# A change to a kernel

A Trainium2 kernel in raw Bass. Each change is traced through the code before it is run; then its result is given, and at the end why.

## The inputs

The reference program's inputs, by name, type and shape:

~~~text
x: float32 [50000, 64]
src: int32 [50000]
dst: int32 [50000]
edge_attr_64: float32 [50000, 64]
edge_weight: float32 [50000]
L0_gnn_W: float32 [6, 64, 64]
L0_gnn_bias: float32 [64]
L1_gnn_W1_w: float32 [64, 64]
L1_gnn_W1_b: float32 [64]
L1_gnn_W2_w: float32 [64, 64]
L1_gnn_W2_b: float32 [64]
L1_gnn_Watt_w: float32 [64, 64]
L1_gnn_Watt_b: float32 [64]
~~~

## The kernel

This version passes the check below. Parts that the changes do not touch are left out, as marked.

~~~python
from contextlib import ExitStack
import concourse.bass as bass
from concourse import mybir
from concourse.alu_op_type import AluOpType as ALU
ACT = mybir.ActivationFunctionType
AX = mybir.AxisListType
F32 = mybir.dt.float32
F16 = mybir.dt.float16
I32 = mybir.dt.int32
P = 128
D = 64
N_NODES = 50000
NT = 392
ROWS = P * NT
T = 14
NC = NT // T
PAIR = 2 * D
PAIRS = T // 2
CW = T * D
FIX = ROWS
EMPTY = ROWS + P
TROWS = ROWS + 2 * P
# ... lines 23 to 25 left out
ROUND = 1.5 * 2.0 ** 23
BIG = 1e30
ORDER = 5
# ... lines 29 to 37 stand in the diff
            step(2 * i + (lo + j), (lo + j) % 2, i + (lo + j) // 2)
def one(c, step):
    step(c, c % 2, c // 2)
def build(nc, x, src, dst, dst_next, edge_w, edge_attr, W, b0, W1, b1, W2, b2, Wa, ba, out, stop=None):
    with ExitStack() as ctx:
        def sb(name, shape, dt=F32):
            return ctx.enter_context(nc.sbuf_tensor(name, shape, dt))
        def ps(name, shape, dt=F32):
            return ctx.enter_context(nc.psum_tensor(name, shape, dt))
        def sem(name):
            return ctx.enter_context(nc.semaphore(name))
# ... lines 49 to 52 left out
        yn_table = dram("yn_table", (TROWS, 2 * D))
# ... lines 54 to 59 left out
        node_pt, xz_pt, htd_pt, yn_pt = by_part(node_rows), by_part(src_xz), by_part(htd_table), by_part(yn_table)
        y_pt = by_part(y_table)
        tab_pt = [by_part(t) for t in tables]
        src_i = sb("src_i", [P, NT], I32)
        dst_i = sb("dst_i", [P, NT], I32)
# ... lines 65 to 71 stand in the diff
        last_first = sb("last_first", [P, NT])
        tmp = sb("tmp", [P, NT])
        hi = sb("hi", [P, NT])
        lo = sb("lo", [P, NT])
        incl = sb("incl", [P, NT])
        rep_i = sb("rep_i", [P, NT], I32)
        reps_i = sb("reps_i", [P, NT], I32)
        ident = sb("ident", [P, P])
        ones = sb("ones", [P, P])
        below = sb("below", [P, P])
        above = sb("above", [P, P])
# ... lines 83 to 94 stand in the diff
        carry_to = sb("carry_to", [P, P])
        v_from = sb("v_from", [P, P])
        ends_in = sb("ends_in", [P, 1])
        small = sb("small", [P, 8])
# ... lines 99 to 112 stand in the diff
        yall = sb("yall", [P, NT * D])
        early = [NT * D]
        def early_room(n):
# ... lines 116 to 118 left out
        iota_h = early_room(NT // 2).bitcast(F16)
# ... lines 120 to 127 left out
        def room(n):
            spare[0] += n
            return yall[:, spare[0] - n:spare[0]]
# ... lines 131 to 134 left out
        thb = room(2 * CW).rearrange("p (b c) -> p b c", b=2)
        ob = room(2 * CW).rearrange("p (b c) -> p b c", b=2)
        spb = room(2 * T * PAIR).rearrange("p (b t d) -> p b t d", b=2, t=T)
        m_all = room(NT + 1)
        den_all = room(NT + 1)
# ... lines 140 to 149 stand in the diff
        psC = ps("psC", [P, 2 * KB])
# ... lines 151 to 156 stand in the diff
            return bass.ds(c * T, T)
        s_turn = sem("sp_turns")
# ... lines 159 to 174 left out
        s_rowx = sem("row_x_rep_set")
        s_row = sem("row_chunk_stored")
        s_rowfree = sem("row_slot_free")
        s_node = sem("node_rows_ready")
# ... lines 179 to 181 left out
        s_linu = sem("linear_used")
        s_started = sem("gathers_started")
# ... lines 184 to 190 stand in the diff
        s_scp = sem("product_transpose_copied")
        s_ymm = sem("y_part_made")
        s_yadd = sem("y_part_added")
        s_tst = sem("table_chunk_stored")
        s_tfree = sem("table_slot_free")
# ... lines 196 to 217 left out
        s_ht = sem("target_rows_stored")
# ... lines 219 to 223 left out
        s_d = sem("score_steps")
# ... lines 225 to 227 left out
        s_nbst = sem("neighbour_sum_stored")
        s_nbfree = sem("neighbour_slot_free")
# ... lines 230 to 235 stand in the diff
        s_utr = sem("update_transposed")
        s_ucp = sem("update_transpose_copied")
# ... lines 238 to 245 left out
        def _(sp):
# ... lines 247 to 258 left out
            for j, b in enumerate((b0, ba, b1, b2)):
                sp.dma_start(brow[:, j, :], b.rearrange("(a d) -> a d", a=1)).then_inc(s_wload, 16)
# ... lines 261 to 263 left out
            sp.dma_start(yn_table[EMPTY:EMPTY + P, :], zrow[:]).then_inc(s_zero, 16)
            def load_x(c, b, n):
# ... lines 266 to 269 left out
                sp.dma_start(rows3(xbuf[:, b, :]), x_pt[:, cols(c), :]).then_inc(s_xin[b], 16)
            def store_row(c, b, n):
                sp.wait_ge(s_rowx, 3 * (c + 1))
                sp.sem_inc(s_turn)
                sp.wait_ge(s_linu, c + 2)
                sp.dma_start(node_pt[:, cols(c), :], gat[:, b]).then_inc(s_row, 16)
# ... lines 276 to 286 left out
            sp.sem_inc(s_node)
            for k in range(1, ORDER + 1):
                g0 = (k - 1) * NC
                def load(c, b, n):
                    if k >= 3:
                        if not isinstance(c, int):
                            sp.wait_ge(s_sub, (k - 3) * NC + c - 1)
                        elif k > 3:
                            sp.wait_ge(s_sub, (k - 3) * NC - 1 + c)
                            sp.sem_inc(s_turn)
# ... lines 297 to 311 stand in the diff
                        sp.sem_inc(s_xzfree)
                    if k < ORDER:
                        sp.wait_ge(s_tst, (g0 + c + 1) * 16)
                        sp.sem_inc(s_tfree)
                    else:
                        sp.wait_ge(s_yadd, g0 + c + 3)
                        sp.dma_start(yn_pt[:, cols(c), 0:D], rows3(yall[:, bass.ds(c * CW, CW)])).then_inc(s_yst, 16)
                        sp.dma_start(y_pt[:, cols(c), :], rows3(yall[:, bass.ds(c * CW, CW)])).then_inc(s_yst, 16)
                def step(c, b, n):
                    store(c, b, n)
                    load(c + 2, b, n + 1)
# ... lines 323 to 327 left out
                if k < ORDER:
# ... lines 329 to 331 left out
                    sp.wait_ge(s_zero, 16 * (ORDER + 1))
                    sp.sem_inc(s_pass)
            sp.wait_ge(s_fixv, 3 * ORDER)
            sp.dma_start(yn_table[FIX:FIX + P, 0:D], yfix[:, 0:D]).then_inc(s_fixst, 16)
            sp.dma_start(y_table[FIX:FIX + P, :], yfix[:, 0:D]).then_inc(s_fixst, 16)
            sp.wait_ge(s_fixst, (ORDER + 1) * 16)
            sp.wait_ge(s_yst, NC * 32)
            sp.wait_ge(s_zero, 16 * (ORDER + 1))
# ... lines 340 to 344 left out
                return
            sp.sem_inc(s_htfree, 2)
# ... lines 347 to 353 stand in the diff
            def load_xz(c, b, n):
                if not isinstance(c, int):
                    sp.wait_ge(s_x1, NC + c - 1)
                    sp.sem_inc(s_turn)
                sp.dma_start(xzb[:, b], xz_pt[:, cols(c), :]).then_inc(s_nl[b], 16)
            def load_edges(c, b, n):
                if not isinstance(c, int):
                    sp.wait_ge(s_linu, 2 * NC + c)
                    sp.sem_inc(s_turn)
                sp.dma_start(rows3(erb[:, b, :]), er_pt[:, cols(c), :]).then_inc(s_ld[b], 16)
# ... lines 364 to 366 left out
                sp.dma_start(rows3(htb[:, b, :]), htd_pt[:, cols(c), :]).then_inc(s_lh[b], 16)
            def store_neighbours(c, b, n):
                sp.wait_ge(s_nb, c + 1)
                sp.sem_inc(s_turn)
                sp.dma_start(yn_pt[:, cols(c), D:PAIR], rows3(sout[:, b, :])).then_inc(s_nbst, 16)
                sp.wait_ge(s_nbst, (c + 1) * 16)
                sp.sem_inc(s_nbfree)
# ... lines 374 to 377 left out
            sp.sem_inc(s_nbfree, 2)
# ... lines 379 to 386 left out
            sp.wait_ge(s_fin, N_FIN)
            sp.dma_start(yn_table[FIX:FIX + P, D:PAIR], yfix[:, D:PAIR]).then_inc(s_fixst, 16)
# ... lines 389 to 411 left out
        def _(pool):
# ... lines 413 to 430 left out
            def row_parts(c, b, n):
# ... lines 432 to 438 left out
                g.tensor_copy(gat[:, b, :, RH:RH + D], rows3(hbuf[:, b, :])).then_inc(s_rowx, 1)
            steps(pool, 0, NC, row_parts)
            pool.wait_ge(s_node, 1)
            def gathers(g0, width, table, indices, freed, at=lambda c: c):
                def chunk(c, b, n):
                    freed(c)
                    pool.sem_inc(s_started)
                    g.tensor_copy(idx[:, b, :], indices[:, cols(at(c))]).then_inc(s_idx, 1)
                    pool.wait_ge(s_idx, g0 + c + 1)
# ... lines 448 to 470 left out
            def freed_targets(c):
                if isinstance(c, int):
                    pool.wait_ge(s_gread, ORDER * NC + c - 1)
                else:
                    pool.wait_ge(s_x1, c - 1)
            gathers(ORDER * NC, ROW, node_rows, dst_i, freed_targets, at=lambda c: (NC - 1) - c)
            def freed_sources(c):
# ... lines 478 to 483 stand in the diff
                else:
                    pool.wait_ge(s_sp, 2 * (c - 1))
            pool.wait_ge(s_yn, 1)
            gathers((ORDER + 2) * NC, PAIR, yn_table, rep_i, freed_nodes)
        @block.scalar
        def _(act):
            a = nc.scalar
            def square(c, b, n):
                act.wait_ge(s_xc, c + 1)
                a.activation(sq[:, b, :], hbuf[:, b, :], ACT.Square).then_inc(s_sq, 1)
            def node_tail(c, b, n):
# ... lines 495 to 498 left out
                a.copy(hT[:], psC[:, 0:CW]).then_inc(s_bcp, 1)
                act.wait_ge(s_lin, c + 1)
                act.wait_ge(s_rowfree, c + 1)
                a.copy(gat[:, b, :, RZ:RZ + D], rows3(psD[:, 0:CW])).then_inc(s_linu, 1)
# ... lines 503 to 506 left out
            act.sem_inc(s_linu)
            one(0, square)
            one(0, node_step)
            steps(act, 1, NC - 1, node_step)
# ... lines 511 to 520 stand in the diff
                return
            def copy_x1(seq, b):
                act.wait_ge(s_ftr, seq + 1)
                a.copy(xT[:], psA[:, 0:CW]).then_inc(s_fcp, 1)
            def squares(seq, b):
                act.wait_ge(s_cen, seq + 1)
                a.activation(sq[:, b, :], psB[:, 0:CW], ACT.Square).then_inc(s_sq, 1)
            def deviations(seq, b):
                act.wait_ge(s_var, NC + seq + 1)
                a.activation(stat[:, b, 3, :], stat[:, b, 2, :], ACT.Sqrt, bias=eps_c[:], scale=1.0 / D
                             ).then_inc(s_sd, 1)
            def copy_h(seq, b):
                act.wait_ge(s_btr, NC + seq + 1)
                a.copy(hT[:], psC[:, 0:CW]).then_inc(s_bcp, 1)
            def target_tail(c, b, n):
                deviations(c, b)
            def target_out(c, b, n):
# ... lines 538 to 544 stand in the diff
                squares(c + 1, 1 - b)
                target_out(c, b, n)
            copy_x1(0, 0)
# ... lines 548 to 557 left out
            def tanh(c, b):
                act.wait_ge(s_linu, 2 * NC + c + 2)
                a.activation(thb[:, b, :], ub[:, b, :], ACT.Tanh).then_inc(s_th, 1)
# ... lines 561 to 566 stand in the diff
                source_front(c + 1, 1 - b)
                tanh(c, b)
            source_front(0, 0)
            one(0, source_step)
            steps(act, 1, NC - 1, source_step)
# ... lines 572 to 574 left out
            act.wait_ge(s_fin, F_MAX)
            a.activation(wts, masked, ACT.Exp, bias=fz[:, 3:4]).then_inc(s_fina, 1)
            a.activation(fz[:, 4:5], fz[:, 0:1], ACT.Exp, bias=fz[:, 3:4]).then_inc(s_fina, 1)
            def update_out(c, b, n):
                for q in range(2):
                    act.wait_ge(s_utr, 2 * c + q + 1)
                    a.copy(hT[:], psC[:, 0:CW]).then_inc(s_ucp, 1)
                act.wait_ge(s_lin, 3 * NC + c + 1)
                a.mul(ob[:, b, :], psD[:, 0:CW], 0.2).then_inc(s_slope, 1)
# ... lines 584 to 595 left out
        def _(pe):
            m = nc.tensor
            pe.wait_ge(s_const, N_CONST)
            pe.wait_ge(s_prep, N_IOTA)
# ... lines 600 to 605 left out
            m.matmul(psA[:, 0:NT], zeros_h, iota_h, start=False, stop=True).then_inc(s_count, 1)
            pe.wait_ge(s_prep, N_CUM)
            m.matmul(psB[:, 0:1], below[:], incl[:, NT - 1:NT], start=True, stop=True).then_inc(s_pe0, 1)
            pe.wait_ge(s_prep, N_DIAG1)
            m.matmul(psD[:, 0:P], ones[:], diag[:], start=True, stop=True).then_inc(s_pe0, 1)
            pe.wait_ge(s_prep, N_DIAG2)
            m.matmul(psD[:, KB:KB + P], ones[:], diag[:], start=True, stop=True).then_inc(s_pe0, 1)
            pe.wait_ge(s_wload, 16 * N_WLOAD)
            m.transpose(psC[:, 0:P], wa_raw, ident[:]).then_inc(s_pe0, 1)
            m.transpose(psC[:, P:P + D], w12_raw, ident[0:D, 0:D]).then_inc(s_pe0, 1)
            pe.wait_ge(s_prep, N_PREP)
            def bias_rows(ps_, j, stop=False):
# ... lines 618 to 624 stand in the diff
                    i_ = m.transpose(psC[:, j * P:(j + 1) * P], hbuf[:, b, j * P:(j + 1) * P], ident[:])
                i_.then_inc(s_btr, 1)
                pe.wait_ge(s_linu, c + 1)
                bias_rows(psD, 0)
                pe.wait_ge(s_bcp, c + 1)
                for j in range(PAIRS):
                    i_ = m.matmul(psD[:, j * P:(j + 1) * P], hT[:, j * P:(j + 1) * P], wmix[:, 0, :],
                                  start=False, stop=(j % 4 == 3 or j == PAIRS - 1))
                i_.then_inc(s_lin, 1)
            steps(pe, 0, NC, linear_h)
            for k in range(1, ORDER + 1):
# ... lines 636 to 648 stand in the diff
                    part = (psB, psD)[b]
                    for j in range(PAIRS):
                        i_ = m.matmul(part[:, j * P:(j + 1) * P], xT[:, j * P:(j + 1) * P], wmix[:, k, :],
# ... lines 652 to 659 stand in the diff
                pe.wait_ge(s_fixa, k)
                m.matmul(psC[:, 2 * P:3 * P], fixT[:], wmix[:, k, :], start=True, stop=True
# ... lines 662 to 664 left out
            pe.wait_ge(s_fixv, 3 * ORDER)
            m.matmul(psC[:, 0:D], v_from[:], yfix[:, 0:D], start=True, stop=True).then_inc(s_vin, 1)
            def front_transpose(seq, b):
                pe.wait_ge(s_x1, seq + 1)
                for j in range(PAIRS):
                    i_ = m.transpose(psA[:, j * P:(j + 1) * P], xbuf[:, b, j * P:(j + 1) * P], ident[:])
                i_.then_inc(s_ftr, 1)
            def front_center(seq, b):
                pe.wait_ge(s_fcp, seq + 1)
                pe.wait_ge(s_h, NC + seq)
                for j in range(PAIRS):
                    i_ = m.matmul(psB[:, j * P:(j + 1) * P], xT[:, j * P:(j + 1) * P], center[:],
                                  start=True, stop=True)
                i_.then_inc(s_cen, 1)
            def attention_map(seq, b):
                pe.wait_ge(s_h, NC + seq + 1)
                for j in range(PAIRS):
                    i_ = m.transpose(psC[:, j * P:(j + 1) * P], hbuf[:, b, j * P:(j + 1) * P], ident[:])
                i_.then_inc(s_btr, 1)
                pe.wait_ge(s_linu, NC + seq + 1)
                bias_rows(psD, 1)
                pe.wait_ge(s_bcp, NC + seq + 1)
                for j in range(PAIRS):
                    i_ = m.matmul(psD[:, j * P:(j + 1) * P], hT[:, j * P:(j + 1) * P], watt[:],
                                  start=False, stop=(j % 4 == 3 or j == PAIRS - 1))
                i_.then_inc(s_lin, 1)
# ... lines 691 to 712 left out
            def update_map(c, b):
# ... lines 714 to 716 left out
                for q in range(2):
                    for j in range(PAIRS):
                        i_ = m.transpose(psC[:, j * P:(j + 1) * P], spb[:, b, q * PAIRS + j, :], ident[:])
                    i_.then_inc(s_utr, 1)
                    pe.wait_ge(s_ucp, 2 * c + q + 1)
                    for j in range(PAIRS):
                        t = q * PAIRS + j
                        i_ = m.matmul(psD[:, t * D:(t + 1) * D], hT[:, j * P:(j + 1) * P], w12[:],
# ... lines 725 to 736 left out
        def _(dve):
# ... lines 738 to 740 left out
            def prep(i_, wait=True):
                i_.then_inc(s_prep, 1)
                done[0] += 1
                if wait:
                    dve.wait_ge(s_prep, done[0])
# ... lines 746 to 785 left out
            prep(v.tensor_scalar(small[:, 1:2], pidx[:], float(EMPTY), None, ALU.add))
            prep(v.scalar_tensor_tensor(out=lo[:], in0=hi[:], scalar=small[:, 1:2], in1=tmp[:],
                                        op0=ALU.mult, op1=ALU.add))
            prep(v.tensor_copy(tmp[:], rep_i[:]))
            prep(v.tensor_tensor(notlast[:], dstf[:], tmp[:], ALU.is_equal))
# ... lines 791 to 801 stand in the diff
            assert done[0] == N_DIAG1
            dve.wait_ge(s_pe0, 2)
            prep(v.tensor_scalar(diag[:], ident[:], dstf[:, NT - 1:NT], None, ALU.mult))
            assert done[0] == N_DIAG2
            prep(v.scalar_tensor_tensor(out=carry_in[:], in0=psD[:, 0:P], scalar=dstf[:, NT - 1:NT],
# ... lines 807 to 817 left out
            for k in (2, 3):
                prep(v.tensor_tensor(wmix[:, k, :], wraw[:, k, :], wraw[:, k + 2, :], ALU.subtract))
                prep(v.tensor_scalar(wmix[:, k, :], wmix[:, k, :], 2.0, None, ALU.mult))
            for k in (4, 5):
                prep(v.tensor_scalar(wmix[:, k, :], wraw[:, k, :], 2.0, None, ALU.mult))
            dve.wait_ge(s_pe0, 5)
# ... lines 824 to 831 stand in the diff
                prep(v.tensor_scalar(center[q, q], center[q, q], -1.0 / D, None, ALU.add))
            prep(v.memset(run[:], 0.0))
            prep(v.memset(fseg[:], 0.0))
            assert done[0] == N_PREP, done[0]
            def centered(c, b, n):
                dve.wait_ge(s_xin[b], 16 * (n + 1))
                v.tensor_reduce(stat[:, b, 0, :], rows3(xbuf[:, b, :]), AX.X, ALU.add).then_inc(s_mean, 1)
# ... lines 839 to 846 left out
            def inverse_deviation(seq, b):
                dve.wait_ge(s_sq, seq + 1)
                v.tensor_reduce(stat[:, b, 2, :], rows3(sq[:, b, :]), AX.X, ALU.add).then_inc(s_var, 1)
                dve.wait_ge(s_sd, seq + 1)
                v.reciprocal(stat[:, b, 0, :], stat[:, b, 3, :]).then_inc(s_rs, 1)
                dve.wait_ge(s_rs, seq + 1)
# ... lines 853 to 859 left out
                normed(c, b, n)
            one(0, centered)
# ... lines 862 to 887 stand in the diff
                fs[0] += 1
                dve.wait_ge(s_fseg, fs[0])
            dve.sem_inc(s_yadd, 2)
            dve.sem_inc(s_tfree, 2)
            for k in range(1, ORDER + 1):
                g0 = (k - 1) * NC
                weight = w1 if k < 3 else w2
                if k == ORDER:
                    dve.wait_ge(s_tfree, (ORDER - 1) * NC + 2)
                def product(c, b, n):
                    dve.wait_ge(s_got[b], 16 * T * ((k - 1) * NC // 2 + n + 1))
                    at = 0
# ... lines 900 to 915 stand in the diff
                    y = yall[:, bass.ds(c * CW, CW)]
                    if k == 1:
# ... lines 918 to 920 left out
                def step(c, b, n):
                    product(c + 1, 1 - b, n + b)
                    y_add(c, b, n)
                one(0, product)
# ... lines 925 to 933 stand in the diff
                    v.tensor_copy(fixp[:, k, D:PAIR], psC[:, 0:D]).then_inc(s_fixv, 1)
                else:
                    v.tensor_tensor(fixp[:, k, D:PAIR], psC[:, 0:D], fixp[:, k - 2, D:PAIR], ALU.subtract
# ... lines 937 to 944 left out
                if k == 1:
                    v.tensor_copy(yfix[:], psC[:, 2 * P:3 * P]).then_inc(s_fixv, 1)
                else:
                    v.tensor_tensor(yfix[:], psC[:, 2 * P:3 * P], yfix[:], ALU.add).then_inc(s_fixv, 1)
# ... lines 949 to 951 left out
            v.tensor_scalar(cfill[:], yfix[:, D:PAIR], ends_in[:], None, ALU.mult).then_inc(s_ysel, 1)
            dve.wait_ge(s_vin, 1)
            v.tensor_copy(vinit[:], psC[:, 0:D]).then_inc(s_vins, 1)
# ... lines 955 to 957 left out
            def x1_of(seq, b, z_rows, x_rows, y_rows):
                v.tensor_tensor(rows3(xbuf[:, b, :]), y_rows, z_rows, ALU.add).then_inc(s_u, 1)
                dve.wait_ge(s_u, seq + 1)
# ... lines 961 to 967 left out
            def fill(c, b, n):
                at = (NC - 1) - c
# ... lines 970 to 973 left out
                base = 2 * T * c
# ... lines 975 to 993 left out
                for s in range(1, T):
                    dve.wait_ge(s_fill, base + max(2 * (s - 1), 1))
                    fill_step(s)
                    carry_step(s - 1)
                dve.wait_ge(s_fill, base + 2 * T - 2)
                carry_step(T - 1)
                dve.wait_ge(s_fill, base + 2 * T)
                dve.wait_ge(s_got[b], 16 * T * (got6 + n + 1))
# ... lines 1002 to 1007 left out
            steps(dve, 1, NC - 1, target_step)
            h1_of(NC - 1, 1)
# ... lines 1010 to 1016 stand in the diff
            def source_x1(c, b, n):
                dve.wait_ge(s_nl[b], 16 * (n + 1))
                dve.wait_ge(s_got[b], 16 * T * (got7 + n + 1))
                x1_of(NC + c, b, xzb[:, b, :, D:PAIR], xzb[:, b, :, 0:D], gat[:, b, :, 0:D])
            def add_attributes(c, b, n):
                dve.wait_ge(s_lin, 2 * NC + c + 1)
                dve.wait_ge(s_ld[b], 16 * (n + 1))
                v.tensor_tensor(ub[:, b, :], psD[:, 0:CW], erb[:, b, :], ALU.add).then_inc(s_linu, 1)
            def scores(c, b, n):
                d0 = 12 * c
                s1, s2, s3 = (sc[:, b, q, :] for q in range(3))
# ... lines 1028 to 1030 left out
                v.tensor_tensor(ub[:, b, :], thb[:, b, :], htb[:, b, :], ALU.mult).then_inc(s_q, 1)
                dve.wait_ge(s_q, c + 1)
                v.tensor_reduce(s1, rows3(ub[:, b, :]), AX.X, ALU.add).then_inc(s_d, 1)
                dve.wait_ge(s_d, d0 + 1)
                v.tensor_scalar(s2, s1, 0.2 / 8.0, None, ALU.mult).then_inc(s_d, 1)
                dve.wait_ge(s_d, d0 + 2)
                v.scalar_tensor_tensor(out=s3, in0=s1, scalar=1.0 / 8.0, in1=s2, op0=ALU.mult, op1=ALU.max
                                       ).then_inc(s_d, 1)
                dve.wait_ge(s_d, d0 + 3)
                v.tensor_tensor_scan(mx, restart[:, cols(c)], s3, m_all[:, bass.ds(c * T, 1)],
                                     ALU.add, ALU.max).then_inc(s_d, 1)
                dve.wait_ge(s_d, d0 + 4)
                v.tensor_tensor(s1, m_all[:, cols(c)], mx, ALU.subtract).then_inc(s_d, 1)
                dve.wait_ge(s_d, d0 + 5)
                v.tensor_scalar(ab[:, b, 0, :], s1, 0.0, None, ALU.min).then_inc(s_d, 1)
# ... lines 1046 to 1056 stand in the diff
                                     ALU.mult, ALU.add).then_inc(s_d, 1)
                dve.wait_ge(s_d, d0 + 2)
                v.tensor_scalar(s1, den, 1e-9, None, ALU.add).then_inc(s_d, 1)
# ... lines 1060 to 1069 stand in the diff
                h1_of(NC + c, b)
            def source_step(c, b, n):
                if not (isinstance(c, int) and c == 0):
# ... lines 1073 to 1086 left out
            one(NC - 1, sums)
            fin = [0]
            def fin_step(i_):
# ... lines 1090 to 1097 stand in the diff
            fin_step(v.tensor_tensor(tmp[:], m_all[:, 1:NT + 1], last_first[:], ALU.mult))
# ... lines 1099 to 1105 stand in the diff
            fin_step(v.tensor_tensor(wts, psC[:, 0:P], carry_to[:], ALU.mult))
            fin_step(v.tensor_tensor(masked, masked, wts, ALU.add))
            fin_step(v.tensor_reduce(m_carry, masked, AX.X, ALU.max))
            fin_step(v.tensor_tensor(m_carry, m_carry, m_first, ALU.max))
            fin_step(v.tensor_scalar(neg_m, m_carry, -1.0, None, ALU.mult))
            assert fin[0] == F_MAX
            dve.wait_ge(s_finm, 2)
            fin_step(v.tensor_copy(wtsT, psC[:, P:2 * P]))
            assert fin[0] == F_WTS
            dve.wait_ge(s_fina, 2)
            fin_step(v.tensor_tensor(d_first, d_first, e_first, ALU.mult))
            dve.wait_ge(s_finm, 3)
# ... lines 1118 to 1123 stand in the diff
            assert fin[0] == N_FIN
            def node_x1(c, b, n):
                dve.wait_ge(s_nl[b], 16 * (NC // 2 + n + 1))
                dve.wait_ge(s_got[b], 16 * T * (got8 + n + 1))
                x1_of(2 * NC + c, b, xzb[:, b, :, D:PAIR], xzb[:, b, :, 0:D], gat[:, b, :, 0:D])
# ... lines 1129 to 1135 left out
            def result(c, b, n):
                dve.wait_ge(s_slope, c + 1)
                v.tensor_tensor(ob[:, b, :], psD[:, 0:CW], ob[:, b, :], ALU.max).then_inc(s_linu, 1)
                dve.wait_ge(s_linu, 3 * NC + c + 2)
                dve.wait_ge(s_ofree, c + 1)
                v.tensor_tensor(sout[:, b, :], ob[:, b, :], xbuf[:, b, :], ALU.add).then_inc(s_o, 1)
# ... lines 1142 to 1146 left out
            dve.wait_ge(s_nbfree, NC + 2)
# ... lines 1148 to 1170 left out
    after = _np.full(ROWS, N_NODES + 1, given['dst'].dtype)
# ... lines 1172 to 1183 left out
~~~

## The check

Each version is built for the chip and then run in the instruction-level simulator with its race detector on. The run must end, and the outputs must be finite and agree with the reference within bounds. A version can fail by a data race, a semaphore race, a deadlock, NaN or inf, wrong values, a read of memory that it has not written, or a refusal by the build. The simulator fills memory that was never written with NaN and refuses most reads of bytes that still belong to an earlier tile. The race detector takes semaphore waits and drains, with what follows from them, as order. Queue order serves between TensorE's matmuls and transposes, except in the row-tile case below; on another engine it does not order a compute instruction's write after an earlier compute instruction's read, whatever the distance. It also counts as data races, when nothing orders them, two engines on one PSUM bank and 32-partition quadrant, reads included; two matmuls from different row tiles of one tiling mode into one bank and quadrant; and two Pool instructions in which different Q7 cores both read or both write the same 16 partitions, the cores being counted from each operand's start partition. A wait on an engine's compute instruction covers its earlier compute instructions. Most reads of SBUF or PSUM bytes last written under another tensor's name are refused, padding included.

## Change 1, to the kernel above

~~~diff
--- before.py
+++ after.py
@@ -29,9 +29,9 @@
 HR = 4
 KB = 512
 STOP = None
-F_DIAG, F_MAX, F_WTS, N_FIN = 1, 13, 14, 20
-N_IOTA, N_CUM, N_REP, N_DIAG1, N_DIAG2, N_PREP = 1, 8, 29, 38, 39, 64
-CHAIN = 2 * T - 1
+F_DIAG, F_MAX, F_WTS, N_FIN = 1, 14, 15, 22
+N_IOTA, N_CUM, N_REP, N_DIAG1, N_DIAG2, N_PREP = 1, 8, 29, 44, 45, 67
+T1 = T + 1
 def steps(eng, lo, hi, step):
     with eng.Fori(0, (hi - lo) // 2) as i:
         for j in range(2):
@@ -65,7 +65,7 @@
         dstf = sb("dstf", [P, NT])
         w1 = sb("w1", [P, NT])
         w2 = sb("w2", [P, NT])
-        same = sb("same", [P, NT])
+        same = sb("same", [P, NC, T1])
         first = sb("first", [P, NT])
         last = sb("last", [P, NT])
         notlast = sb("notlast", [P, NT])
@@ -83,12 +83,12 @@
         center = sb("center", [P, P])
         pidx_i = sb("pidx_i", [P, 1], I32)
         pidx = sb("pidx", [P, 1])
+        first_row = sb("first_row", [P, 1], I32)
         zrow = sb("zrow", [P, PAIR])
         wmix = sb("wmix", [P, 6, PAIR])
         watt = sb("watt", [P, PAIR])
         w12 = sb("w12", [P, D])
         brow = sb("brow", [1, 4, D])
-        bias = sb("bias", [1, 3, 8, D])
         eps_c = sb("eps_c", [P, 1])
         diag = sb("diag", [P, P])
         carry_in = sb("carry_in", [P, P])
@@ -99,14 +99,16 @@
         idx = sb("idx", [P, 2, T], I32)
         gat = sb("gat", [P, 2, T, ROW])
         xbuf = sb("xbuf", [P, 2, CW])
-        hbuf = sb("hbuf", [P, 2, CW])
+        keep = sb("keep", [P, 2, D * T1])
+        hbuf = keep[:, :, 0:CW]
         xT = sb("xT", [P, CW])
         hT = sb("hT", [P, CW])
         sq = sb("sq", [P, 2, CW])
-        run = sb("run", [P, 2, CW])
+        run = sb("run", [P, 2, D * T1])
         sout = sb("sout", [P, 2, CW])
         stat = sb("stat", [P, 2, 4, T])
         fseg = sb("fseg", [P, D])
+        fpart = sb("fpart", [P, D])
         fixp = sb("fixp", [P, ORDER + 1, PAIR])
         fixT = sb("fixT", [P, P])
         yfix = sb("yfix", [P, PAIR])
@@ -140,10 +142,13 @@
         restart = room(NT)
         ab = room(2 * 2 * T).rearrange("p (b k t) -> p b k t", b=2, k=2)
         sc = room(2 * 4 * T).rearrange("p (b k t) -> p b k t", b=2, k=4)
+        decay = room(2 * T1).rearrange("p (b t) -> p b t", b=2)
+        dx = room(2 * T1 * D).rearrange("p (b c) -> p b c", b=2)
         masked = room(P)
         wts = room(P)
         wtsT = room(P)
         nd = room(D + 1)
+        first_yn = room(PAIR)
         fz = room(16)
         psA = ps("psA", [P, 2 * KB])
         psB = ps("psB", [P, 2 * KB])
@@ -151,6 +156,12 @@
         psD = ps("psD", [P, 2 * KB])
         def rows3(ap):
             return ap.rearrange("p (t d) -> p t d", d=D)
+        def scanned(b, lo_=1, hi_=T1):
+            return run[:, b, :].rearrange("p (d t) -> p t d", t=T1)[:, lo_:hi_, :]
+        def last_scanned(b):
+            return run[:, b, :].rearrange("p (d t) -> p d t", t=T1)[:, :, T]
+        def expand(rows, b, out_):
+            return nc.scalar.copy(out_.rearrange("p (d t) -> p d t", t=T1), rows.unsqueeze(1).to_broadcast([P, D, T1]))
         def over_d(ap):
             return ap.unsqueeze(2).to_broadcast([P, T, D])
         def cols(c):
@@ -184,7 +195,9 @@
         s_got = [sem(f"gathered{b}") for b in range(2)]
         s_gread = sem("gather_read")
         s_scan = sem("scan_steps")
-        s_rlast = sem("scan_done")
+        s_keep = sem("keep_expanded")
+        s_relay = sem("sums_by_row_made")
+        s_fsum = sem("first_segment_sums")
         s_sub = sem("older_product_subtracted")
         s_prev = [sem(f"older_product_loaded{b}") for b in range(2)]
         s_str = sem("product_transposed")
@@ -230,6 +243,7 @@
         s_fin = sem("attention_fix_steps")
         s_finm = sem("attention_fix_products")
         s_fina = sem("attention_fix_exponentials")
+        s_fgot = sem("first_sums_gathered")
         s_yn = sem("update_table_ready")
         s_nl = [sem(f"node_xz_loaded{b}") for b in range(2)]
         s_sp = sem("sum_and_product_made")
@@ -297,15 +311,13 @@
                         sp.dma_start(rows3(xbuf[:, b, :]), tab_pt[k - 3][:, cols(c), :]).then_inc(s_prev[b], 16)
                 def store(c, b, n):
                     if k < 3:
-                        sp.wait_ge(s_rlast, g0 + c + 1)
+                        sp.wait_ge(s_relay, g0 + c + 1)
                         sp.sem_inc(s_turn)
-                        rows = run
                     elif k < ORDER:
                         sp.wait_ge(s_sub, (k - 3) * NC + c + 1)
                         sp.sem_inc(s_turn)
-                        rows = sout
                     if k < ORDER:
-                        sp.dma_start(tab_pt[k - 1][:, cols(c), :], rows3(rows[:, b, :])).then_inc(s_tst, 16)
+                        sp.dma_start(tab_pt[k - 1][:, cols(c), :], rows3(sout[:, b, :])).then_inc(s_tst, 16)
                     if k == 1:
                         sp.dma_start(xz_pt[:, cols(c), :], gat[:, b, :, 0:2 * D]).then_inc(s_xz, 16)
                         sp.wait_ge(s_xz, (c + 1) * 16)
@@ -347,7 +359,7 @@
             def store_target(c, b, n):
                 sp.wait_ge(s_linu, NC + c + 2)
                 sp.sem_inc(s_turn)
-                sp.dma_start(htd_pt[:, cols((NC - 1) - c), :], rows3(run[:, b, :])).then_inc(s_ht, 16)
+                sp.dma_start(htd_pt[:, cols((NC - 1) - c), :], rows3(run[:, b, 0:CW])).then_inc(s_ht, 16)
                 sp.wait_ge(s_ht, (c + 1) * 16)
                 sp.sem_inc(s_htfree)
             steps(sp, 0, NC, store_target)
@@ -478,6 +490,9 @@
                 pool.wait_ge(s_x1, NC + c - 1)
             pool.wait_ge(s_pass, ORDER)
             gathers((ORDER + 1) * NC, D, y_table, reps_i, freed_sources)
+            pool.wait_ge(s_nbfree, NC + 2)
+            g.indirect_dma_start(first_yn, None, yn_table[0:ROWS, :],
+                                 bass.IndirectOffsetOnAxis(ap=first_row[:], axis=0)).then_inc(s_fgot, 16)
             def freed_nodes(c):
                 if isinstance(c, int):
                     pool.wait_ge(s_x1, 2 * NC + c - 1)
@@ -511,10 +526,26 @@
             one(NC - 1, node_tail)
             for k in range(1, ORDER + 1):
                 g0 = (k - 1) * NC
+                def keep_of(c, b, n):
+                    if not (k == 1 and isinstance(c, int)):
+                        act.wait_ge(s_scan, 2 * (g0 + c - 1))
+                    expand(same[:, bass.ds(c, 1), :].rearrange("p a t -> p (a t)"), b, keep[:, b, :]
+                           ).then_inc(s_keep, 1)
                 def copy(c, b, n):
+                    if k < 3:
+                        act.wait_ge(s_scan, 2 * (g0 + c + 1))
+                        act.wait_ge(s_tfree, g0 + c + 1)
+                        a.copy(rows3(sout[:, b, :]), scanned(b)).then_inc(s_relay, 1)
                     act.wait_ge(s_str, g0 + c + 1)
                     a.copy(xT[:], psA[:, 0:CW]).then_inc(s_scp, 1)
-                steps(act, 0, NC, copy)
+                def step(c, b, n):
+                    copy(c, b, n)
+                    keep_of(c + 2, b, n + 1)
+                one(0, keep_of)
+                one(1, keep_of)
+                steps(act, 0, NC - 2, step)
+                one(NC - 2, copy)
+                one(NC - 1, copy)
                 act.wait_ge(s_fixm, 3 * k - 1)
                 a.copy(fixT[:], psC[:, P:2 * P]).then_inc(s_fixa, 1)
             if stop == "y":
@@ -538,7 +569,7 @@
                 copy_h(c, b)
                 act.wait_ge(s_lin, NC + c + 1)
                 act.wait_ge(s_htfree, c + 1)
-                a.copy(run[:, b, :], psD[:, 0:CW]).then_inc(s_linu, 1)
+                a.copy(run[:, b, 0:CW], psD[:, 0:CW]).then_inc(s_linu, 1)
             def target_step(c, b, n):
                 copy_x1(c + 1, 1 - b)
                 deviations(c, b)
@@ -561,6 +592,8 @@
             def exponentials(c, b):
                 act.wait_ge(s_d, 12 * c + 7)
                 a.activation(ab[:, b], ab[:, b], ACT.Exp).then_inc(s_exp, 1)
+                act.wait_ge(s_d, 12 * c + 8)
+                expand(decay[:, b, :], b, dx[:, b, :]).then_inc(s_keep, 1)
             def source_step(c, b, n):
                 if not (isinstance(c, int) and c == 0):
                     exponentials(c - 1, 1 - b)
@@ -618,7 +651,7 @@
                 for q in range(2):
                     n = min(KB, CW - q * KB)
                     m.matmul(ps_[:, q * KB:q * KB + n], ones[0:1, :],
-                             bias[:, j].rearrange("a t d -> a (t d)")[:, 0:n], start=True, stop=False)
+                             brow[:, j, :].unsqueeze(1).to_broadcast([1, n // D, D]), start=True, stop=False)
             def linear_h(c, b, n):
                 pe.wait_ge(s_h, c + 1)
                 for j in range(PAIRS):
@@ -636,13 +669,11 @@
                 g0 = (k - 1) * NC
                 def y_part(c, b, n):
                     if k < 3:
-                        pe.wait_ge(s_rlast, g0 + c + 1)
-                        made = run
+                        pe.wait_ge(s_relay, g0 + c + 1)
                     else:
                         pe.wait_ge(s_sub, (k - 3) * NC + c + 1)
-                        made = sout
                     for j in range(PAIRS):
-                        i_ = m.transpose(psA[:, j * P:(j + 1) * P], made[:, b, j * P:(j + 1) * P], ident[:])
+                        i_ = m.transpose(psA[:, j * P:(j + 1) * P], sout[:, b, j * P:(j + 1) * P], ident[:])
                     i_.then_inc(s_str, 1)
                     pe.wait_ge(s_yadd, g0 + c + 1)
                     pe.wait_ge(s_scp, g0 + c + 1)
@@ -652,8 +683,8 @@
                                       start=True, stop=True)
                     i_.then_inc(s_ymm, 1)
                 steps(pe, 0, NC, y_part)
-                pe.wait_ge(s_rlast, k * NC)
-                m.matmul(psC[:, 0:D], carry_in[:], run[:, 1, CW - D:CW], start=True, stop=True
+                pe.wait_ge(s_scan, 2 * k * NC)
+                m.matmul(psC[:, 0:D], carry_in[:], last_scanned(1), start=True, stop=True
                          ).then_inc(s_fixm, 1)
                 pe.wait_ge(s_fixv, 3 * k - 1)
                 m.transpose(psC[:, P:2 * P], fixp[:, k, :], ident[:]).then_inc(s_fixm, 1)
@@ -791,11 +822,18 @@
             prep(v.tensor_copy(rep_i[:], lo[:]))
             assert done[0] == N_REP
             prep(v.tensor_scalar(last[:], notlast[:], -1.0, 1.0, ALU.mult, ALU.add))
-            prep(v.memset(same[:, 0:1], 0.0))
-            prep(v.tensor_copy(same[:, 1:NT], notlast[:, 0:NT - 1]))
+            prep(v.memset(tmp[:, 0:1], 0.0))
+            prep(v.tensor_copy(tmp[:, 1:NT], notlast[:, 0:NT - 1]))
+            prep(v.memset(same[:], 0.0))
+            prep(v.tensor_copy(same[:, :, 1:T1], tmp[:].rearrange("p (c t) -> p c t", t=T)))
             prep(v.tensor_scalar(first[:], dstf[:], dstf[:, 0:1], None, ALU.is_equal))
             prep(v.tensor_tensor(last_first[:, 0:NT - 1], first[:, 0:NT - 1], last[:, 0:NT - 1], ALU.mult))
             prep(v.tensor_copy(last_first[:, NT - 1:NT], first[:, NT - 1:NT]))
+            prep(v.tensor_tensor(tmp[:], iota_h, last_first[:], ALU.mult))
+            prep(v.tensor_reduce(small[:, 3:4], tmp[:], AX.X, ALU.add))
+            prep(v.scalar_tensor_tensor(out=small[:, 4:5], in0=pidx[:], scalar=float(NT), in1=small[:, 3:4],
+                                        op0=ALU.mult, op1=ALU.add))
+            prep(v.tensor_copy(first_row[:], small[:, 4:5]))
             prep(v.tensor_tensor(small[:, 2:3], first[:, NT - 1:NT], notlast[:, NT - 1:NT], ALU.mult))
             prep(v.tensor_scalar(ends_in[:], small[:, 2:3], -1.0, 1.0, ALU.mult, ALU.add))
             prep(v.tensor_scalar(diag[:], ident[:], dstf[:, 0:1], None, ALU.mult))
@@ -824,8 +862,6 @@
             prep(v.tensor_copy(watt[:], psC[:, 0:P]))
             prep(v.tensor_copy(w12[:], psC[:, P:P + D]))
             prep(v.tensor_tensor(brow[:, 2, :], brow[:, 2, :], brow[:, 3, :], ALU.add))
-            for j in range(3):
-                prep(v.tensor_copy(bias[:, j], brow[:, j, :].unsqueeze(1).to_broadcast([1, 8, D])))
             prep(v.tensor_copy(center[:], ident[:]))
             for h in range(2):
                 q = slice(h * D, (h + 1) * D)
@@ -862,26 +898,13 @@
             one(0, node_step)
             steps(dve, 1, NC - 1, node_step)
             one(NC - 1, normed)
-            def scan(seq, c, b, terms, keep):
-                base = seq * CHAIN
-                def run_step(t):
-                    before = run[:, 1 - b, CW - D:CW] if t == 0 else run[:, b, (t - 1) * D:t * D]
-                    return v.scalar_tensor_tensor(out=run[:, b, t * D:(t + 1) * D], in0=before, scalar=keep(t),
-                                                  in1=terms[:, t * D:(t + 1) * D], op0=ALU.mult, op1=ALU.add)
-                def first_step(t):
-                    return v.scalar_tensor_tensor(out=fseg[:], in0=run[:, b, t * D:(t + 1) * D],
-                                                  scalar=last_first[:, bass.ds(c * T + t, 1)], in1=fseg[:],
-                                                  op0=ALU.mult, op1=ALU.add)
-                run_step(0).then_inc(s_scan, 1)
-                for t in range(1, T):
-                    dve.wait_ge(s_scan, base + max(2 * (t - 1), 1))
-                    run_step(t).then_inc(s_rlast if t == T - 1 else s_scan, 1)
-                    if t > 1:
-                        dve.wait_ge(s_scan, base + 2 * t - 1)
-                    first_step(t - 1).then_inc(s_scan, 1)
-                dve.wait_ge(s_rlast, seq + 1)
-                dve.wait_ge(s_scan, base + CHAIN - 1)
-                first_step(T - 1).then_inc(s_scan, 1)
+            def scan_start(seq, b):
+                v.tensor_copy(run[:, b, :].rearrange("p (d t) -> p d t", t=T1)[:, :, 0], last_scanned(1 - b)
+                              ).then_inc(s_scan, 1)
+            def scan(seq, b, keep_):
+                dve.wait_ge(s_scan, 2 * seq + 1)
+                v.tensor_tensor_scan(run[:, b, :], keep_, run[:, b, :], 0.0, ALU.mult, ALU.add).then_inc(s_scan, 1)
+                dve.wait_ge(s_scan, 2 * seq + 2)
             fs = [0]
             def fseg_step(i_):
                 i_.then_inc(s_fseg, 1)
@@ -900,16 +923,27 @@
                     if k == 1:
                         at = RH
                         v.tensor_copy(hi[:, cols(c)], gat[:, b, :, RREP]).then_inc(s_vins, 1)
-                    v.tensor_tensor(rows3(hbuf[:, b, :]), gat[:, b, :, at:at + D], over_d(weight[:, cols(c)]),
+                    if k < 3 and not (k == 1 and isinstance(c, int)):
+                        dve.wait_ge(s_relay, g0 + c - 1)
+                    v.tensor_tensor(scanned(b), gat[:, b, :, at:at + D], over_d(weight[:, cols(c)]),
                                     ALU.mult).then_inc(s_gread, 1)
+                    scan_start(g0 + c, b)
                     dve.wait_ge(s_gread, g0 + c + 1)
-                    if k < ORDER:
-                        dve.wait_ge(s_tfree, g0 + c + 1)
-                    scan(g0 + c, c, b, hbuf[:, b, :], lambda t: same[:, bass.ds(c * T + t, 1)])
+                    dve.wait_ge(s_keep, g0 + c + 1)
+                    scan(g0 + c, b, keep[:, b, :])
                     if k >= 3:
                         dve.wait_ge(s_prev[b], 16 * ((k - 3) * NC // 2 + n + 1))
-                        v.tensor_tensor(sout[:, b, :], run[:, b, :], xbuf[:, b, :], ALU.subtract
+                        if k < ORDER:
+                            dve.wait_ge(s_tfree, g0 + c + 1)
+                        v.tensor_tensor(rows3(sout[:, b, :]), scanned(b), rows3(xbuf[:, b, :]), ALU.subtract
                                         ).then_inc(s_sub, 1)
+                    v.tensor_tensor(rows3(sq[:, b, :]), scanned(b), over_d(last_first[:, cols(c)]),
+                                    ALU.mult).then_inc(s_fsum, 1)
+                    dve.wait_ge(s_fsum, 3 * (g0 + c) + 1)
+                    v.tensor_reduce(fpart[:], sq[:, b, :].rearrange("p (t d) -> p d t", d=D), AX.X, ALU.add).then_inc(s_fsum, 1)
+                    dve.wait_ge(s_fsum, 3 * (g0 + c) + 2)
+                    v.tensor_tensor(fseg[:], fseg[:], fpart[:], ALU.add).then_inc(s_fsum, 1)
+                    dve.wait_ge(s_fsum, 3 * (g0 + c) + 3)
                 def y_add(c, b, n):
                     dve.wait_ge(s_ymm, g0 + c + 1)
                     part = (psB, psD)[b][:, 0:CW]
@@ -925,9 +959,7 @@
                 one(0, step)
                 steps(dve, 1, NC - 1, step)
                 if k >= 3:
-                    dve.wait_ge(s_scan, k * NC * CHAIN)
                     fseg_step(v.tensor_tensor(fseg[:], fseg[:], fixp[:, k - 2, 0:D], ALU.subtract))
-                dve.wait_ge(s_scan, k * NC * CHAIN)
                 dve.wait_ge(s_fixm, 3 * k - 2)
                 v.tensor_tensor(fixp[:, k, 0:D], psC[:, 0:D], fseg[:], ALU.add).then_inc(s_fixv, 1)
                 if k < 3:
@@ -1010,7 +1042,9 @@
             dve.wait_ge(s_x1, NC)
             v.memset(m_all, 0.0).then_inc(s_vins, 1)
             fseg_step(v.memset(den_all, 0.0))
-            fseg_step(v.tensor_scalar(restart, same[:], -1.0, BIG, ALU.add, ALU.mult))
+            fseg_step(v.tensor_scalar(restart.rearrange("p (c t) -> p c t", t=T), same[:, :, 1:T1], -1.0, BIG,
+                                      ALU.add, ALU.mult))
+            fseg_step(v.memset(decay, 0.0))
             dve.wait_ge(s_vins, NC + 2)
             got7 = (ORDER + 1) * NC // 2
             got8 = (ORDER + 2) * NC // 2
@@ -1046,11 +1080,13 @@
                 v.tensor_tensor(ab[:, b, 1, :], s3, mx, ALU.subtract).then_inc(s_d, 1)
             def sums(c, b, n):
                 d0 = 12 * c + 7
-                s4, s1 = sc[:, b, 3, :], sc[:, b, 0, :]
+                s4, s1 = decay[:, b, 1:T1], sc[:, b, 0, :]
                 den = den_all[:, bass.ds(c * T + 1, T)]
+                scan_start(ORDER * NC + c, b)
                 dve.wait_ge(s_exp, c + 1)
-                v.tensor_tensor(s4, ab[:, b, 0, :], same[:, cols(c)], ALU.mult).then_inc(s_d, 1)
-                v.tensor_tensor(rows3(thb[:, b, :]), rows3(hbuf[:, b, :]), over_d(ab[:, b, 1, :]),
+                v.tensor_tensor(s4, ab[:, b, 0, :], same[:, bass.ds(c, 1), 1:T1].rearrange("p a t -> p (a t)"),
+                                ALU.mult).then_inc(s_d, 1)
+                v.tensor_tensor(scanned(b), rows3(hbuf[:, b, :]), over_d(ab[:, b, 1, :]),
                                 ALU.mult).then_inc(s_hw, 1)
                 dve.wait_ge(s_d, d0 + 1)
                 v.tensor_tensor_scan(den, s4, ab[:, b, 1, :], den_all[:, bass.ds(c * T, 1)],
@@ -1060,10 +1096,11 @@
                 dve.wait_ge(s_d, d0 + 3)
                 v.reciprocal(s1, s1).then_inc(s_d, 1)
                 dve.wait_ge(s_hw, c + 1)
-                scan(ORDER * NC + c, c, b, thb[:, b, :], lambda t: sc[:, b, 3, t:t + 1])
+                dve.wait_ge(s_keep, ORDER * NC + c + 1)
+                scan(ORDER * NC + c, b, dx[:, b, :])
                 dve.wait_ge(s_d, d0 + 4)
                 dve.wait_ge(s_nbfree, c + 1)
-                v.tensor_tensor(rows3(sout[:, b, :]), rows3(run[:, b, :]), over_d(s1), ALU.mult
+                v.tensor_tensor(rows3(sout[:, b, :]), scanned(b), over_d(s1), ALU.mult
                                 ).then_inc(s_nb, 1)
                 v.tensor_copy(sc[:, b, 2, 0:1], s1[:, 0:1]).then_inc(s_d, 1)
             def source_h(c, b, n):
@@ -1090,8 +1127,7 @@
                 i_.then_inc(s_fin, 1)
                 fin[0] += 1
                 dve.wait_ge(s_fin, fin[0])
-            m_first, d_first, m_carry, neg_m, e_first, d_all = (fz[:, q:q + 1] for q in range(6))
-            dve.wait_ge(s_scan, (ORDER + 1) * NC * CHAIN)
+            m_first, d_first, m_carry, neg_m, e_first, d_all, d_own = (fz[:, q:q + 1] for q in range(7))
             dve.wait_ge(s_d, 12 * NC)
             fin_step(v.tensor_scalar(diag[:], ident[:], m_all[:, NT:NT + 1], None, ALU.mult))
             assert fin[0] == F_DIAG
@@ -1099,7 +1135,8 @@
             fin_step(v.tensor_reduce(m_first, tmp[:], AX.X, ALU.add))
             fin_step(v.tensor_tensor(tmp[:], den_all[:, 1:NT + 1], last_first[:], ALU.mult))
             fin_step(v.tensor_reduce(d_first, tmp[:], AX.X, ALU.add))
-            fin_step(v.tensor_copy(nd[:, 0:D], run[:, 1, CW - D:CW]))
+            fin_step(v.tensor_scalar(d_own, d_first, 1e-9, None, ALU.add))
+            fin_step(v.tensor_copy(nd[:, 0:D], last_scanned(1)))
             fin_step(v.tensor_copy(nd[:, D:D + 1], den_all[:, NT:NT + 1]))
             fin_step(v.tensor_scalar(masked, carry_to[:], -1.0, BIG, ALU.add, ALU.mult))
             dve.wait_ge(s_finm, 1)
@@ -1118,6 +1155,8 @@
             fin_step(v.tensor_tensor(d_all, psC[:, 2 * P + D:2 * P + D + 1], d_first, ALU.add))
             fin_step(v.tensor_scalar(d_all, d_all, 1e-9, None, ALU.add))
             fin_step(v.reciprocal(d_all, d_all))
+            dve.wait_ge(s_fgot, 16)
+            fin_step(v.tensor_scalar(fseg[:], first_yn[:, D:PAIR], d_own, None, ALU.mult))
             fin_step(v.scalar_tensor_tensor(out=fseg[:], in0=fseg[:], scalar=e_first,
                                             in1=psC[:, 2 * P:2 * P + D], op0=ALU.mult, op1=ALU.add))
             fin_step(v.tensor_scalar(yfix[:, D:PAIR], fseg[:], d_all, None, ALU.mult))
~~~

### Trace

1. Hunks in order.
 - Constants: F_MAX 14, F_WTS 15, N_FIN 22, N_DIAG1 44, N_DIAG2 45, N_PREP 67; `CHAIN` goes, `T1` = 15.
 - SBUF: `same` becomes [P, 28, 15]; `first_row` is added; `bias` goes; `hbuf` becomes a view `keep[:, :, 0:CW]`; `run` becomes [P, 2, 960]; `fpart` is added.
 - Room in `yall`: `decay`, `dx`, `first_yn`. Helpers: `scanned`, `last_scanned`, `expand`.
 - Semaphores: `s_rlast` goes; `s_keep`, `s_relay`, `s_fsum`, `s_fgot` are added.
 - SP: product stores read `sout` after `s_relay`; the target store reads `run[:, b, 0:CW]`.
 - Pool: a gather into `first_yn`.
 - Scalar: `keep_of` writes `keep`, a relay copies `run` to `sout`, the target copy is narrowed, and `dx` is expanded.
 - PE: bias rows broadcast from `brow`, transposes from `sout`, carry product from `last_scanned(1)`.
 - Vector: prep, whole-chunk scan, first-segment sums, attention sums, final fix.

2. Counts. Between N_REP and N_DIAG1 the two steps on `same` become two on `tmp` plus two on `same`, and four `first_row` steps join: 38 + 6 = 44. N_DIAG2 = 45. Three `bias` copies leave: 64 + 6 - 3 = 67. In the final fix `d_own` precedes F_MAX (13 to 14) and the `first_yn` product follows F_WTS (20 to 22). All agree.

3. Scan arithmetic. Is the carry right? `same[:, :, 0]` is zeroed by the memset and `scan_start` puts the previous last row in column 0 of each d. With keep 0 there, the state becomes 0 times the old state plus the carry, so the d-major flat scan restarts at each of the 64 values. Columns 1 to 14 take keep times state plus term. For chunk 0 the carry comes from `run`, cleared by `v.memset(run[:], 0.0)`. The in-place scan reads each element before writing that same element. The waits on 2*seq+1 and 2*seq+2 match the two increments per chunk.

4. `sout` and `run` reuse for k < 3. The relay for chunk c waits `s_scan` 2*(g0+c+1) and `s_tfree` g0+c+1. The PE's older read of the same `sout` slot is covered by the earlier Scalar wait on `s_str`. For c = 2 Vector waits `s_relay` g0+1, so relay 0 is complete before `scanned(0)` is overwritten. At k = 3 the relays of k = 2 precede the `s_str` and `s_ymm` that `y_add` waited for. This closes.

5. `keep` reuse inside the passes. At k = 1, `keep_of(2)` waits `s_scan` 2, so scan 0 is done; a middle trip, c = 14, waits 26, so scan 12 is done. At k = 2, c = 0 waits 2*27 = 54, scan 26, the same slot. This closes among the scans.

6. The first two writes of `keep` differ. The guard is `if not (k == 1 and isinstance(c, int))`, so `one(0, keep_of)` and `one(1, keep_of)` at k = 1 issue no wait at all. Their bytes are `keep[:, 0, :]` and `keep[:, 1, :]`, whose first 896 columns are now `hbuf[:, 0, :]` and `hbuf[:, 1, :]`. Who is still using `hbuf`? Chunk 26 lives in slot 0 and chunk 27 in slot 1. Readers are the PE transposes in `linear_h` and Pool's `g.tensor_copy(gat[:, b, :, RH:RH + D], rows3(hbuf[:, b, :])).then_inc(s_rowx, 1)`.

7. The PE read is covered: Scalar's `node_tail(27)` waits `s_lin` 28, and that increment follows the transposes. Is Pool's read of chunk 27 covered? Its completion is announced on `s_rowx`, target 3*28 = 84, and SP waits for that in `store_row`. The printed waits of `node_tail(27)` are `s_lin` 28 and `s_rowfree` 28. The `s_lin` path comes from Vector's `s_h` through PE; Pool's copy is a separate branch fed by `hbuf`. PE's printed waits in `linear_h` are `s_h`, `s_linu` and `s_bcp`, none from Pool.

8. Could `s_rowfree` 28 cover it? The wait stands in front of Scalar's own write of `gat[:, 1, :, RZ:...]` for chunk 27, and SP stores chunk 27 only after `sp.wait_ge(s_linu, c + 2)`, which needs that Scalar write. So `s_rowfree` 28 cannot depend on chunk 27's store. It does not prove that Pool's chunk 27 copy has completed.

9. Could `s_row`, `s_node` or the gathers order it? SP increments `s_node` after the row stores, and Pool waits for it. Scalar does not wait for it before `one(1, keep_of)`. Previously `hbuf` was rewritten by Vector's `product`, after `dve.wait_ge(s_got[b], ...)`, whose gathers come after `s_node`; that chain protected the old write. The new writer stands before any such wait. Lines 495 to 498 of `node_tail` and 503 to 506 are left out. The latter are traced before chunk 27's trip; the former stand ahead of the `hT` copy. The printed code gives no Pool wait on Scalar.

10. Result of the overlap: Scalar may write `keep[:, 1, :]` while Pool still reads `hbuf[:, 1, :]` of chunk 27. The Trainium skill's architecture overview says engines run in parallel and only semaphores order them. For slot 0, Pool's chunk 26 copy is likewise uncovered by anything printed.

11. Remaining places, briefly. `dx` for chunk c is written after `s_d` 12*c+8, which Vector posts after the scan of c-2; its column 0 is expanded from the zeroed `decay`. In the attention phase chunk 0's carry is stale but finite, and `same` is 0 at the first row. The broadcast bias operand has 8*64 = 512 and 6*64 = 384 columns, within a bank each. `first_yn` is gathered after `s_nbfree` NC+2, and Vector waits `s_fgot` 16 before reading it. `fpart` and `fseg` are separated by the `s_fsum` waits.

12. Weighing: arithmetic, counts and the later phases hold up. The fault is the wait-free first expansions into the storage that `hbuf` shares, against Pool's last row copies. It concerns missing order, so the detector can report it whether or not the bytes actually spoil. The forecast is a data race at the start of pass k = 1; the reservation is the left-out part of `node_tail`.

Verdict before the run: it fails with a data race (chance of passing: 14 in 100).

### Result

The version failed with a data race.

~~~text
RaceCondition: Single-core race (core 0)
WRITE(keep) without proper synchronization with prior op READ(keep) which is Pool instruction #98, but this WRITE is only synchronized with Pool instructions through #95.
Prior Instruction I-841 :  PL TensorCopy out=[dt.float32@gat_set+128:[[5404, 128], [193, 14], [1, 64]]] in=[dt.float32@keep_set:[[1920, 128], [1, 896]]]  update:S[row_x_rep_set]++1
Current Instruction I-2700 : ACT TensorCopy out=[dt.float32@keep_set:[[1920, 128], [1, 960]]] in=[dt.float32@same_set:[[420, 128], [0, 64], [1, 15]]]  update:S[keep_expanded]++1
~~~

## Trying a fix

Steps 6 and 10 found it: I-2700, the 960-column expansion into slot 0, is ordered only through Pool #95, while I-841, Pool #98, reads 896 columns there. Both initial expansions need Pool's last row copies finished; `s_rowx` at `3 * NC` covers both slots.

~~~diff
--- before.py
+++ after.py
@@ -530,4 +530,6 @@
                     if not (k == 1 and isinstance(c, int)):
                         act.wait_ge(s_scan, 2 * (g0 + c - 1))
+                    else:
+                        act.wait_ge(s_rowx, 3 * NC)
                     expand(same[:, bass.ds(c, 1), :].rearrange("p a t -> p (a t)"), b, keep[:, b, :]
                            ).then_inc(s_keep, 1)
~~~

The count `3 * NC` is 84, the value SP already awaits for chunk 27, so both slots are free before `keep_of` writes them. Scalar has by then finished `node_tail(27)`, so Pool and SP should not depend on the waiting Scalar. The wait adds no storage or increment. A later fault hidden by the first, perhaps in `dx`, the relays or the `first_yn` gather, remains the main risk; the printed orders there appear closed. Chance of passing: 83 in 100.

The patched version passed the check.

The run confirms that a Scalar wait on Pool's row copies removes the reported race and that no further fault shows in the check; the patched version was not run on a chip. The patch cures the fault and keeps the whole change. Slot 0 needs only chunk 26's copy, count 81, so at 84 its expansion gives up overlapping chunk 27's copy. The same wait before slot 1 is the needed one there, though no run tested it alone.

## Why change 1 failed

In the old kernel Vector rewrote `hbuf` after `s_got`, whose gathers follow Pool's `pool.wait_ge(s_node, 1)`; SP raises `s_node` only after the row stores, and those wait for Pool's copies. The deciding rule, that engines run in parallel and only semaphores order them, is in the Trainium skill's architecture overview. It calls such unsynchronised access a real hazard, so a chip could store `same` values as node rows.

The trace in hindsight. Steps 6 to 10 decided it: shared bytes, wait-free first writes, no order from Pool's last row copies reaching Scalar. The argument was worked out on chunk 27 and slot 1. The message names slot 0, which step 10 only added as "likewise uncovered by anything printed".

Step 6 is incomplete where it says "Readers are the PE transposes in `linear_h` and Pool's" copy: Scalar's `square` and Vector's `normed` also read `hbuf`, though Vector's `s_sq` wait followed by Scalar's own `s_var` wait covers the first, and `s_h` through PE to Scalar's `s_lin` wait covers the second.

The counts recompute: 44, 45, 67, 14, 15, 22, and waits 26, 54 and 84. Steps 7 and 9 rested partly on the left-out lines 432 to 438 and 495 to 498; the message settles that nothing there ordered the Pool copy that it names before Scalar's write. The patched version bears out step 11's claims as far as the check goes.

Step 3's sentence that chunk 0's carry comes from the cleared `run` holds at k = 1 only: each later pass starts from the last row of the pass before, which is harmless because `same` is 0 at the first row.

To carry over. When a buffer becomes a view of storage that new instructions write, list every earlier read and write under the old name that may still be running, and check that the first new writes are ordered after each of them, by a wait or an explicit drain, or by what follows from earlier ones.
